# A change to a kernel

A Trainium2 kernel in raw Bass. Each change is traced through the code before it is run; then its result is given, and at the end why.

## The inputs

The reference program's inputs, by name, type and shape:

~~~text
L0_attn_x: float32 [8, 1024, 512]
L0_attn_time_decay: float32 [512]
L0_attn_time_first: float32 [512]
L0_attn_time_mix_k: float32 [1, 1, 512]
L0_attn_time_mix_v: float32 [1, 1, 512]
L0_attn_time_mix_r: float32 [1, 1, 512]
L0_attn_Wk: float32 [512, 512]
L0_attn_Wv: float32 [512, 512]
L0_attn_Wr: float32 [512, 512]
L0_attn_Wo: float32 [512, 512]
L0_ffn_scores: float32 [2048, 8]
L0_ffn_expert_weights: float32 [2048, 2]
L0_ffn_top_experts: int32 [2048, 2]
L0_ffn_w1: float32 [512, 4096]
L0_ffn_w2: float32 [4096, 512]
L0_c: float32 [8, 512]
L0_wmod: float32 [512, 3072]
~~~

## The kernel

This version passes the check below. Parts that the changes do not touch are left out, as marked.

~~~python
import math
from contextlib import ExitStack
import concourse.bass as bass
from concourse import mybir
P = 128
F32 = mybir.dt.float32
F32R = mybir.dt.float32r
ALU = mybir.AluOpType
ACT = mybir.ActivationFunctionType
EPS = 1e-5
LN_EXP_SET = 6
NEG_HUGE = -1e38
GATE_FLOOR = 0.25
LOG_CAP = 34 * math.log(2.0)
R_FLOOR = -29.0
LOG_SCALE = 1.375 * 2.0 ** -20
B, T, C = 8, 1024, 512
CT = C // P
ST = 512
# ... lines 20 to 31 left out
MK, MV, MR, MO = range(4)
SPLIT = 3
SCALE1, SHIFT1, SCALE2, SHIFT2 = range(4)
def network(nc, io, per, scratch, out):
    with ExitStack() as ctx:
        def sb(name, shape, dt=F32):
            return ctx.enter_context(nc.sbuf_tensor(name, shape, dt))
        def sem(name):
            return ctx.enter_context(nc.semaphore(name))
# ... lines 41 to 51 left out
        xres = sb("xres", [P, TT_, C])
# ... lines 53 to 57 left out
        kp, er = kp_er[:, 0], kp_er[:, 1]
# ... lines 59 to 82 left out
        per["wT_hi"] = sb("wT_hi", [P, SPLIT, CT, C], F32R)
        per["wT_lo"] = sb("wT_lo", [P, SPLIT, CT, C], F32R)
# ... lines 85 to 108 left out
        f_gate = at("ffn_gate", [P, PAIRS, C], w_at + 44 * KB)
# ... lines 110 to 113 left out
        w2raw = at("w2raw", [P, FT, C], whole_at + 15 * KB)
        w2_hi = at("w2_hi", [P, FT, C], whole_at + 19 * KB, F32R)
        w2_lo = [at("w2_lo_first", [P, C], gate_at, F32R), w2_lo_second]
        y_rest = at("y_rest", [P, TOKT - TT_, C], mix_at)
# ... lines 118 to 121 left out
        hq_hi = [at(f"hq_hi{q}", [P, FT, 2, ST], h_hi_at[q], F32R) for q in range(2)]
        proj = [ctx.enter_context(nc.psum_tensor(f"proj{m}", [P, 2, ST], F32)) for m in range(3)]
        misc = ctx.enter_context(nc.psum_tensor("misc", [P, 2, ST], F32))
        up = [proj[0][:, 0], proj[0][:, 1], proj[1][:, 0], proj[1][:, 1]]
# ... lines 126 to 131 stand in the diff
        wmod1 = whole[:, 0:2].rearrange("p m c t -> p (m c t)").rearrange("p (k n) -> p k n", k=CT)
        wmod_gb = xres
        mod_rows = ha[0:B, 0:2, :]
        gate_rows, gate_abs = xres[0:B, 0:2, :], xres[0:B, 2:4, :]
        pair1 = state[:, 1].rearrange("p a i t -> p (a i t)")
        wmod_ga = pair1[:, 506:506 + CT * C].rearrange("p (k n) -> p k n", k=CT)
        silu_exp, silu_den, silu_rec = (
            pair1[:, i * CT * B:(i + 1) * CT * B].rearrange("p (c b) -> p c b", c=CT) for i in range(3))
        siluT = per["siluT"]
        chan_ps = misc[:, 0, 0:5 * CT]
        cT_ps = misc[:, 1, 0:CT * B].rearrange("p (k b) -> p k b", k=CT)
        wmod2 = xin[:].rearrange("p h t c -> p (h t) c").rearrange("p (k q) c -> p k q c", k=CT)
        mod2_ps = misc[:, 0, 0:2 * CT * B].rearrange("p (q c b) -> p q c b", q=2, c=CT)
        mod1_ps = proj[1][:, 0, 0:2 * CT * B].rearrange("p (q c b) -> p q c b", q=2, c=CT)
# ... lines 146 to 156 stand in the diff
        const_ready = sem("const_ready")
        decay_ready = sem("decay_ready")
        cT_in_psum = sem("cT_in_psum")
        c_exp_ready = sem("c_exp_ready")
        silu_step = sem("silu_step")
        mod_rows_in_psum = sem("mod_rows_in_psum")
        mod_rows_ready = sem("mod_rows_ready")
        mod1_in_psum = sem("mod1_in_psum")
        mod1_ready = sem("mod1_ready")
        gates_in_psum = sem("gates_in_psum")
        gates_taken = sem("gates_taken")
# ... lines 168 to 173 left out
        wt_hi_ready = sem("wt_hi_ready")
        wt_hi_copied = sem("wt_hi_copied")
        wt_lo_ready = sem("wt_lo_ready")
# ... lines 177 to 292 left out
        def _(sp):
            def load_w1(g, q, static):
                at = slice(g, g + 1) if static else bass.ds(g, 1)
                for i, first in ((0, A11), (1, A21)):
                    sp.dma_start(w1q[q][:, first:first + 2].rearrange("p j k f -> p (j k) f"),
                                 w1_rows[at, i].rearrange("o p k f -> (o p) k f")).then_inc(w1_loaded[q], 16)
            def load_w2(g, static):
                at = slice(g, g + 1) if static else bass.ds(g, 1)
                sp.dma_start(w2raw[:], w2_rows[at].rearrange("o p f n -> (o p) f n")).then_inc(w2_loaded, 16)
            def load_y(c):
                dest = y_rest[:, 4 * c - 4:4 * c] if c else y_first[:]
                sp.dma_start(dest, rows[:, 4 * c:4 * c + 4]).then_inc(f_x_loaded[c], 16)
            def load_x(b, h):
                s = b * 2 + h
                sp.dma_start(xin[:, h], x_rows[bass.ds(s, 1)].rearrange("o p t c -> (o p) t c")
                             ).then_inc(x_loaded[h], 16)
            def load_gate(b):
                sp.dma_start(gate[:], scratch["gates"][0, bass.ds(b, 1), :].to_broadcast([P, C])
                             ).then_inc(gate_loaded, 16)
            def residual(step, half, second):
# ... lines 313 to 330 stand in the diff
                for h in range(2):
                    s = b * 2 + h
                    if first and h == 1:
                        sp.wait_ge(gate_rows_ready, 1)
                        sp.dma_start(scratch["gates"].rearrange("g b c -> b g c"), gate_rows).then_inc(gates_stored, 16)
                        sp.wait_ge(gates_stored, 16)
                        load_gate(b)
                    if not first and h == 1:
                        sp.wait_ge(res_ready, b * 8)
                        load_gate(b)
                    if left > h:
                        sp.wait_ge(xnT_in_psum, s * 4 + 8)
                        load_x(b + 1 + h, 1 - h)
                    if left == 0 and h == 0:
                        sp.wait_ge(xnT_in_psum, STEPS * 4)
                        sp.dma_start(wmod2.rearrange("p k q c -> p k (q c)"), wmod_rows[:, :, 3 * C:5 * C]
# ... lines 347 to 349 left out
                    if left == 0 and h == 0:
                        for half in range(2):
                            sp.wait_ge(out_stored[half], NTOK // ST * 16)
                        for half in range(2):
                            sp.wait_ge(mix_added[half], (STEPS - 1) * 16)
# ... lines 355 to 362 left out
            sp.wait_ge(mod2_in_psum, 1)
            load_w1(0, 0, True)
            sp.wait_ge(in_psum[0], STEPS * 2)
            load_y(1)
            sp.wait_ge(in_psum[1], STEPS * 2)
            load_y(2)
            sp.wait_ge(in_psum[2], STEPS * 2)
# ... lines 370 to 372 left out
            sp.dma_start(ew[:], io["ew"].rearrange("(n p) k -> p n k", p=P)).then_inc(ew_loaded, 16)
            sp.wait_ge(w2lo_ready, 2)
            load_w2(1, True)
            with sp.Fori(1, GROUPS // 2) as it:
                for j in range(2):
                    g = it * 2 + j
                    sp.wait_ge(p4_in_psum, g * 2 - 2)
                    load_w1(g, j, False)
                    sp.wait_ge(w2lo_ready, g * 2)
                    load_w2(g, False)
            sp.wait_ge(p4_in_psum, QUADS - 2)
            for b in range(PAIRS):
                sp.dma_start(f_gate[:, b], per["gates"][1, b:b + 1, :].to_broadcast([P, C])).then_inc(gates_loaded, 16)
            sp.dma_start(x1[:], rows[:, LATE:TOKT]).then_inc(x1_loaded, 16)
            for t in range(TT_):
                sp.wait_ge(sum_ready, t + 1)
                sp.dma_start(rows[:, LATE + t], y[LATE + t]).then_inc(final_stored, 16)
            sp.wait_ge(final_stored, TT_ * 16)
# ... lines 391 to 396 stand in the diff
            pool.memset(per["log_cap"][:], LOG_CAP).then_inc(eps_ready, 1)
            pool.wait_ge(ident_zero, 1)
            pool.affine_select(out=per["ident"][:], in_=per["ident"][:], compare_op=ALU.not_equal, fill=1.0, base=0,
                               pattern=[[-1, P]], channel_multiplier=1).then_inc(ident_ready, 1)
            def add_states(u, p, q, old):
# ... lines 402 to 406 left out
                pool.dma_start(num[:, q], st[:, 1, :, 0:ST], accum_op=ALU.add).then_inc(num_added, 16)
            def add_shifted_products(s):
                for c in range(0, CT, 2):
                    pool.wait_ge(mixprod_ready, s * 12 + 8 + c + 2)
                    pool.wait_ge(shiftprod_ready, s * 4 + c + 2)
                    pool.dma_start(mix[2][:, c:c + 2], y_first[:, c:c + 2], accum_op=ALU.add).then_inc(mix_added[c // 2], 16)
# ... lines 413 to 427 left out
            pool.wait_ge(x_copied[1], B * 16)
            for t in range(TT_):
                pool.wait_ge(res_ready, step * 4 + t + 1)
                pool.dma_start(out_rows[step, :, t], xres[:, t], accum_op=ALU.add).then_inc(out_stored[t // 2], 16)
            for half in range(2):
                pool.wait_ge(out_stored[half], (step + 2) * 16)
            for n in range(LATE):
                pool.wait_ge(scaled_ready, n + 1)
                pool.dma_start(rows[:, n], y[n], accum_op=ALU.add).then_inc(out_added, 16)
            pool.wait_ge(out_added, LATE * 16)
        @block.scalar
        def _(act):
            def chunk_rstd(c):
# ... lines 441 to 444 left out
                nc.scalar.activation(f_rstd[:, ts], f_lnv[:, ts], ACT.Exp, scale=-0.5).then_inc(f_rstd_ready, 1)
# ... lines 446 to 465 left out
            def x_leading(p, slot):
# ... lines 467 to 477 left out
                nc.scalar.activation(xq_hi[p][:, slot], xq[p][source], ACT.Copy).then_inc(xhi_ready, 1)
            def w1_leading(g, q, old):
# ... lines 480 to 482 left out
                for a, z in ((A22, S1), (S1, S4 + 1)):
                    nc.scalar.activation(w1q_hi[q][:, a - 1:z - 1], w1q[q][:, a:z], ACT.Copy).then_inc(w1hi_ready, 1)
            def w2_leading(g, dest):
                act.wait_ge(w2_loaded, g * 16 + 16)
                for f in range(FT):
                    nc.scalar.activation(dest[:, f], w2raw[:, f], ACT.Copy).then_inc(w2hi_ready, 1)
            def take_p1(n, q, old):
# ... lines 490 to 494 left out
                nc.scalar.activation(hq[q][:, 0, 0], up[0], ACT.Copy).then_inc(p1_taken, 1)
            def gelu(n, q, which, new_q0=False, new_q1=False):
# ... lines 497 to 503 left out
                    for half in range(2):
                        act.wait_ge(out_stored[half], STEPS * 16 + 16)
                nc.scalar.activation(hq_hi[q][:, i, l], hq[q][:, i, l], ACT.Copy).then_inc(hhi_ready, 1)
# ... lines 507 to 513 stand in the diff
            def rstd_of(s):
                act.wait_ge(mv_ready, s * 4 + 4)
                nc.scalar.activation(lnv[:], mv[:, :, 1], ACT.Ln, bias=per["eps"][:, 0:1]).then_inc(lnv_ready, 1)
                act.wait_ge(lnv_ready, s + 1)
                nc.scalar.activation(rstd[:], lnv[:], ACT.Exp, scale=-0.5).then_inc(rstd_ready, 1)
# ... lines 519 to 523 left out
            def modulate(s, b, cs, first_step):
                act.wait_ge(mod_ready, b + 1)
                act.wait_ge(shift_ready, s + 1)
                if not first_step:
                    act.wait_ge(mixsum_ready, s * 8)
                    act.wait_ge(shiftprod_ready, s * 4)
                for c in cs:
                    act.wait_ge(xnT_in_psum, s * 4 + c + 1)
                    nc.scalar.activation(hT[:, c, 1:ST + 1], misc[:, c % 2], ACT.Identity,
                                         bias=mod[:, SHIFT1, c:c + 1], scale=mod[:, SCALE1, c:c + 1]
                                         ).then_inc(hT_ready, 1)
            def mixprods(s, m, cs, old):
                if old:
                    act.wait_ge(in_psum[m], s * 2)
                for c in cs:
                    if m == 0:
                        act.wait_ge(hT_ready, s * 4 + c + 1)
                    nc.scalar.activation(mix[m][:, c], hT[:, c, 1:ST + 1], ACT.Copy,
                                         scale=per["chan"][:, m, c:c + 1]).then_inc(mixprod_ready, 1)
            def shifted_products(s, old):
                if old:
                    act.wait_ge(in_psum[2], s * 2)
                for k in range(0, CT, 2):
                    if old:
                        act.wait_ge(mix_added[k // 2], s * 16)
                    for c in range(k, k + 2):
                        nc.scalar.activation(mix[2][:, c], hT[:, c, 1:ST + 1], ACT.Copy,
                                             scale=per["chan"][:, 2, c:c + 1]).then_inc(mixprod_ready, 1)
                    for c in range(k, k + 2):
                        nc.scalar.activation(y_first[:, c], hT[:, c, 0:ST], ACT.Copy,
                                             scale=per["one_less_mix"][:, 2, c:c + 1]).then_inc(shiftprod_ready, 1)
            def mix_leading(s, m, by_dma=False):
                for k in range(0, CT, 2):
                    if by_dma:
                        act.wait_ge(mix_added[k // 2], s * 16 + 16)
                    else:
                        act.wait_ge(mixsum_ready, s * 8 + 4 * m + k + 2)
                    nc.scalar.activation(mix_hi[:, m, k:k + 2], mix[m][:, k:k + 2], ACT.Copy).then_inc(mixhi_ready, 1)
            def evacuate_r(u, old):
# ... lines 563 to 565 left out
                nc.scalar.activation(er, proj[2][:], ACT.Relu, bias=per["r_floor"][:, 0:1]).then_inc(r_taken, 1)
                act.wait_ge(r_taken, u + 1)
                nc.scalar.activation(er, er, ACT.Exp, bias=per["r_floor"][:, 0:1], scale=-1.0).then_inc(er_ready, 1)
            def state_weights(u, p):
# ... lines 570 to 577 left out
                nc.scalar.activation(e1[:], e1[:], ACT.Exp, scale=-1.0).then_inc(e1_ready, 1)
                act.wait_ge(ha_arg, u * 2 + 2)
                nc.scalar.activation(ha[:], ha[:], ACT.Exp, scale=-1.0).then_inc(ha_ready, 1)
            def output_weight(u, p, q, old):
                if old:
                    act.wait_ge(y_ready, u - 1)
                for i in range(2):
                    c = 2 * p + i
                    nc.scalar.activation(gw[:, q, i], kp[:, i], ACT.Relu, bias=per["cap_less_u"][:, c:c + 1],
                                         scale=-1.0).then_inc(gw_arg, 1)
                act.wait_ge(gw_arg, u * 2 + 2)
                nc.scalar.activation(gw[:, q], gw[:, q], ACT.Exp, bias=per["log_cap"][:, 0:1], scale=-1.0
# ... lines 590 to 593 left out
            def inverse(u, q):
                act.wait_ge(log_ready, u + 1)
                nc.scalar.activation(gw[:, q], gw[:, q], ACT.Exp, bias=per["log_shift"][:, 0:1], scale=-1.0
                                     ).then_inc(inv_ready, 1)
            act.add_instruction(mybir.InstLoadActFuncSet(name=nc.get_next_instruction_name(),
# ... lines 599 to 631 stand in the diff
                    u = b * 4 + 2 * h
                    ahead = not (last and h == 1)
                    nb = b + h
                    behind = not (first and h == 0)
                    if ahead:
                        modulate(s + 1, nb, range(CT), False)
                        mixprods(s + 1, 0, range(CT), True)
                    if last and h == 1:
                        chunk_modulate(0, range(0, 2))
                    evacuate_r(u, behind)
                    if ahead:
                        mix_leading(s + 1, 0)
# ... lines 644 to 648 left out
                    output_weight(u + 1, 1, 1, behind)
                    if not behind:
# ... lines 651 to 654 left out
                        x_leading(0, B21)
                        w1_leading(0, 0, False)
                    if ahead:
                        mixprods(s + 1, 1, range(CT), True)
                    if not behind:
                        output_weights(2)
                        output_weights(3)
                    if not last:
                        rstd_of(s + 2)
                    elif h == 0:
                        chunk_rstd(0)
                        chunk_normalise(0)
                    if not last:
                        shifted_products(s + 1, True)
                    evacuate_r(u + 1, True)
                    if ahead:
                        mix_leading(s + 1, 1)
                    log_den(u + 1, 1)
                    inverse(u + 1, 1)
                    if not last:
                        normalise(s + 2, h)
                    if ahead:
                        if last:
                            mixprods(s + 1, 2, range(CT), True)
                        if not last:
                            mix_leading(s + 1, 2, True)
                        state_weights(u + 2, 0)
                        if last:
                            mix_leading(s + 1, 2)
# ... lines 684 to 733 left out
        def _(pe):
# ... lines 735 to 741 left out
            def first_p1(n, p, q, g, old, new_x):
# ... lines 743 to 745 left out
                if new_x:
                    pe.wait_ge(xlo_ready, 7 * p + X_ORDER.index(B11) + 1)
                    pe.wait_ge(xT_ready, 8)
                product(0, A11, B11, p, q).then_inc(p1_in_psum, 1)
            def first_p6(n, p, q, old, new_x):
                if old:
                    pe.wait_ge(c12_ready, n)
                if new_x:
                    pe.wait_ge(xlo_ready, 7 * p + X_ORDER.index(T2) + 1)
                product(1, S2, T2, p, q).then_inc(p6_in_psum, 1)
            def first_p5(n, p, q, old, new_x):
                if old:
                    pe.wait_ge(c21_ready, n)
                if new_x:
                    pe.wait_ge(xlo_ready, 7 * p + X_ORDER.index(T1) + 1)
# ... lines 761 to 763 left out
            def first_p7(n, p, q, old, new_x):
# ... lines 765 to 767 left out
                if new_x:
                    pe.wait_ge(xlo_ready, 7 * p + X_ORDER.index(T3) + 1)
                product(3, S3, T3, p, q).then_inc(p7_in_psum, 1)
            def first_p2(n, p, q, new_x):
                pe.wait_ge(p1_taken, n + 1)
                if new_x:
                    pe.wait_ge(xlo_ready, 7 * p + X_ORDER.index(B21) + 1)
                product(0, A12, B21, p, q).then_inc(p2_in_psum, 1)
            def first_p34(n, p, q, new_x):
                pe.wait_ge(u_ready, n + 1)
                if new_x:
                    pe.wait_ge(xlo_ready, 7 * p + X_ORDER.index(B22) + 1)
                product(1, S4, B22, p, q).then_inc(p3_in_psum, 1)
                pe.wait_ge(u5_ready, n + 1)
                if new_x:
                    pe.wait_ge(xlo_ready, 7 * p + X_ORDER.index(N4) + 1)
# ... lines 784 to 823 left out
            def transposes(s, h, cs, old):
                pe.wait_ge(xn_ready, s * 4 + 4)
                for c in cs:
                    if c >= 2:
                        pe.wait_ge(hT_ready, s * 4 + c - 1)
                    elif old:
                        pe.wait_ge(res_ready, s * 4 - 8)
                    for t in range(TT_):
                        last = nc.tensor.transpose(misc[:, c % 2, t * P:(t + 1) * P], xin[:, h, t, c * P:(c + 1) * P],
                                                   per["ident"][:])
                    last.then_inc(xnT_in_psum, 1)
# ... lines 835 to 857 left out
            def out_project(s, b, h, ts, ahead):
                pe.wait_ge(y_ready, s * 2 + 2)
                for t in ts:
                    if t >= 2:
                        pe.wait_ge(res_ready, s * 4 + t - 1)
                    elif ahead:
# ... lines 864 to 867 left out
                    for c in range(CT):
                        last = nc.tensor.matmul(misc[:, t % 2], yT[:, h, c, t * P:(t + 1) * P],
                                                per["wT"][:, MO - SPLIT, c],
                                                start=(c == 0), stop=(c == CT - 1))
                    last.then_inc(o_in_psum, 1)
# ... lines 873 to 883 stand in the diff
                pe.wait_ge(w_loaded[MO], 16)
                for c in cs:
                    if c < 2:
                        pe.wait_ge(hT_ready, 7 + c)
                    else:
                        pe.wait_ge(wo_ready, c - 1)
                    for t in range(CT):
# ... lines 891 to 896 stand in the diff
                                            stop=(k == CT - 1))
                return last
            def second_modulation():
# ... lines 900 to 906 left out
                last.then_inc(mod2_in_psum, 1)
            def gates(g):
                pe.wait_ge(hT_ready, 3 + g)
# ... lines 910 to 954 stand in the diff
                    s = b * 2 + h
                    u = b * 4 + 2 * h
                    ahead = not (last and h == 1)
                    behind = not (first and h == 0)
# ... lines 959 to 962 left out
                    if behind:
                        out_project(s - 1, b - 1 + h, 1 - h, range(0, 2), ahead)
                    else:
                        transpose_output_weights(range(0, 2))
                    if ahead:
                        project(s + 1, 1 - h, 0, u + 2, range(0, 1), True)
                    if behind:
                        out_project(s - 1, b - 1 + h, 1 - h, range(2, 4), ahead)
# ... lines 971 to 1010 left out
            def turn(it, first, last):
                for j in range(4):
# ... lines 1013 to 1015 left out
                    before = n - 1
# ... lines 1017 to 1031 left out
        def _(dve):
# ... lines 1033 to 1059 left out
            def chunk_neg_mean_rstd(c):
# ... lines 1061 to 1063 left out
                nc.vector.scalar_tensor_tensor(out=f_nmr[:, ts], in0=f_mv[:, ts, 0], scalar=-1.0, in1=f_rstd[:, ts],
                                               op0=ALU.mult, op1=ALU.mult).then_inc(f_nmr_ready, 1)
# ... lines 1066 to 1070 left out
            def x_sums(p):
                dve.wait_ge(xT_ready, 8 * p + 8)
                dve.wait_ge(xlo_ready, 7 * p + X_ORDER.index(B21) + 1)
# ... lines 1074 to 1078 left out
            def x_rest(p, slot):
                if p == 0 and slot in (B11, B21):
                    dve.wait_ge(in_psum[0 if slot == B11 else 1], STEPS * 2)
                dve.wait_ge(xhi_ready, 7 * p + X_ORDER.index(slot) + 1)
# ... lines 1083 to 1085 left out
            def u_sum(n, q):
                dve.wait_ge(p1_taken, n + 1)
                dve.wait_ge(p6_in_psum, n + 1)
                nc.vector.tensor_tensor(hq[q][:, 1, 0], up[1], hq[q][:, 0, 0], ALU.add).then_inc(u_ready, 1)
            def u5_sum(n, q):
                dve.wait_ge(u_ready, n + 1)
                dve.wait_ge(p5_in_psum, n + 1)
                nc.vector.tensor_tensor(hq[q][:, 0, 1], up[2], hq[q][:, 1, 0], ALU.add).then_inc(u5_ready, 1)
            def p7_sums(n, q):
                dve.wait_ge(u5_ready, n + 1)
                dve.wait_ge(p7_in_psum, n + 1)
                nc.vector.tensor_tensor(hq[q][:, 1, 1], up[3], hq[q][:, 0, 1], ALU.add).then_inc(c22_ready, 1)
                nc.vector.tensor_tensor(hq[q][:, 1, 0], up[3], hq[q][:, 1, 0], ALU.add).then_inc(u7_ready, 1)
            def c11_sum(n, q):
                dve.wait_ge(p2_in_psum, n + 1)
                nc.vector.tensor_tensor(hq[q][:, 0, 0], up[0], hq[q][:, 0, 0], ALU.add).then_inc(c11_ready, 1)
            def c12_sum(n, q):
                dve.wait_ge(p3_in_psum, n + 1)
                nc.vector.tensor_tensor(hq[q][:, 0, 1], up[1], hq[q][:, 0, 1], ALU.add).then_inc(c12_ready, 1)
            def c21_sum(n, q):
                dve.wait_ge(p4_in_psum, n + 1)
                dve.wait_ge(u7_ready, n + 1)
                nc.vector.tensor_tensor(hq[q][:, 1, 0], up[2], hq[q][:, 1, 0], ALU.add).then_inc(c21_ready, 1)
# ... lines 1109 to 1113 left out
            def accumulate(n, p, t, old, since=None):
# ... lines 1115 to 1121 left out
                nc.vector.tensor_tensor(y[tile], down[t % 4], y[tile], ALU.add).then_inc(f_y_ready, 1)
            def scale(n, p, t):
                dve.wait_ge(f_y_ready, n * 8 + t + 1)
                tile = p * 8 + t
                nc.vector.scalar_tensor_tensor(out=y[tile], in0=y[tile], scalar=wsum[:, tile:tile + 1],
                                               in1=f_gate[:, p], op0=ALU.mult, op1=ALU.mult).then_inc(scaled_ready, 1)
            def early_finish(t):
                tile = LATE + t
                dve.wait_ge(f_y_ready, (QUADS - 2) * 8 + TT_ + t + 1)
                nc.vector.scalar_tensor_tensor(out=y[tile], in0=y[tile], scalar=wsum[:, tile:tile + 1],
                                               in1=f_gate[:, 1], op0=ALU.mult, op1=ALU.mult).then_inc(early_scaled, 1)
            def early_residual(t):
                dve.wait_ge(early_scaled, t + 1)
                dve.wait_ge(x1_loaded, 16)
                nc.vector.tensor_tensor(y[LATE + t], y[LATE + t], x1[:, t], ALU.add).then_inc(early_sum, 1)
            def last_finish(t):
                tile = LATE + t
                dve.wait_ge(y_in_psum, QUADS * 8 - TT_ + t + 1)
                nc.vector.scalar_tensor_tensor(out=x1[:, t], in0=down[t], scalar=wsum[:, tile:tile + 1],
                                               in1=f_gate[:, 1], op0=ALU.mult, op1=ALU.mult).then_inc(last_scaled, 1)
                dve.wait_ge(last_scaled, t + 1)
                dve.wait_ge(early_sum, TT_)
                nc.vector.tensor_tensor(y[tile], y[tile], x1[:, t], ALU.add).then_inc(sum_ready, 1)
# ... lines 1145 to 1153 left out
            def neg_mean_rstd(s, old):
# ... lines 1155 to 1158 left out
                nc.vector.scalar_tensor_tensor(out=nmr[:], in0=mv[:, :, 0], scalar=-1.0, in1=rstd[:],
                                               op0=ALU.mult, op1=ALU.mult).then_inc(nmr_ready, 1)
# ... lines 1161 to 1174 left out
            def add_shifted(s, m, cs):
                for c in cs:
                    if m == 0 and c == 0:
                        dve.wait_ge(shift_ready, s + 1)
                    dve.wait_ge(mixprod_ready, s * 12 + 4 * m + c + 1)
                    nc.vector.scalar_tensor_tensor(out=mix[m][:, c], in0=hT[:, c, 0:ST],
                                                   scalar=per["one_less_mix"][:, m, c:c + 1], in1=mix[m][:, c],
                                                   op0=ALU.mult, op1=ALU.add).then_inc(mixsum_ready, 1)
            def mix_rest(s, m, ks):
                for k in ks:
                    dve.wait_ge(mixhi_ready, s * 2 * SPLIT + 2 * m + k // 2 + 1)
                    nc.vector.tensor_tensor(mix_lo[:, m, k:k + 2], mix[m][:, k:k + 2], mix_hi[:, m, k:k + 2],
                                            ALU.subtract).then_inc(mixlo_ready, 1)
# ... lines 1188 to 1195 left out
            def running_max(u, p):
# ... lines 1197 to 1205 left out
                nc.vector.tensor_tensor(kp[:], proj[0][:], st[:, 0, :, 0:ST], ALU.subtract).then_inc(kp_ready, 1)
            def denominator_states(u, p):
# ... lines 1208 to 1210 left out
                for i in range(2):
                    nc.vector.tensor_tensor_scan(st[:, 2, i, 1:ST + 1], e1[:, i], ha[:, i], st[:, 2, i, 0:1],
                                                 ALU.mult, ALU.add).then_inc(den_state, 1)
            def weighted_values(u, q):
                dve.wait_ge(in_psum[1], u + 1)
                dve.wait_ge(den_state, u * 2 + 2)
                nc.vector.tensor_tensor(ha[:], ha[:], proj[1][:], ALU.mult).then_inc(e2v_ready, 1)
                dve.wait_ge(gw_ready, u + 1)
                nc.vector.tensor_tensor(num[:, q], gw[:, q], proj[1][:], ALU.mult).then_inc(n2_ready, 1)
            def numerator_states(u, p):
                st = state[:, p]
                dve.wait_ge(e2v_ready, u + 1)
                for i in range(2):
                    nc.vector.tensor_tensor_scan(st[:, 1, i, 1:ST + 1], e1[:, i], ha[:, i], st[:, 1, i, 0:1],
                                                 ALU.mult, ALU.add).then_inc(num_state, 1)
            def denominator(u, p, q):
                dve.wait_ge(n2_ready, u + 1)
                nc.vector.tensor_tensor(gw[:, q], gw[:, q], state[:, p, 2, :, 0:ST], ALU.add).then_inc(den_ready, 1)
            def full_denominator(u, q):
                dve.wait_ge(er_ready, u + 1)
                dve.wait_ge(den_ready, u + 1)
                nc.vector.scalar_tensor_tensor(out=gw[:, q], in0=er, scalar=1.0, in1=gw[:, q], op0=ALU.add,
                                               op1=ALU.mult).then_inc(full_den_ready, 1)
            def output(u, p, q, h, s, wait_free):
# ... lines 1235 to 1238 left out
                nc.vector.tensor_tensor(yT[:, h, 2 * p:2 * p + 2], num[:, q], gw[:, q], ALU.mult).then_inc(y_ready, 1)
            def residual(step, b, ts, old):
                dve.wait_ge(gate_loaded, b * 16 + 16)
                for t in ts:
                    dve.wait_ge(o_in_psum, step * 4 + t + 1)
                    if old and t % 2 == 0:
                        dve.wait_ge(out_stored[t // 2], step * 16)
                    nc.vector.tensor_tensor(xres[:, t], misc[:, t % 2], gate[:], ALU.mult).then_inc(res_ready, 1)
            def low_weights(m, cs, both=False):
# ... lines 1248 to 1287 stand in the diff
            dve.wait_ge(bn_ready, 4)
# ... lines 1289 to 1318 stand in the diff
                for h in range(2):
                    s = b * 2 + h
                    u = b * 4 + 2 * h
                    ahead = not (last and h == 1)
                    behind = not (first and h == 0)
                    if ahead:
# ... lines 1325 to 1331 left out
                    if behind:
                        output(u - 1, 1, 1, 1 - h, s - 1, False)
                    if ahead:
                        add_shifted(s + 1, 0, range(CT))
# ... lines 1336 to 1340 left out
                    if ahead:
                        mix_rest(s + 1, 0, (0, 2))
                    output(u, 0, 0, h, s, not first)
                    if not last:
                        stats(s + 2, h, b * 16 + 32, range(2, TT_), True)
                        dve.wait_ge(bn_ready, s * 4 + 12)
                    elif h == 0:
                        chunk_stats(0)
                    else:
                        w1_sums(0, 0)
                    denominator_states(u + 1, 1)
                    if not last:
                        aggregate()
                    weighted_values(u + 1, 1)
                    if not last:
                        neg_mean_rstd(s + 2, True)
                    if last and h == 0:
                        chunk_neg_mean_rstd(0)
                    numerator_states(u + 1, 1)
                    denominator(u + 1, 1, 1)
                    if behind:
                        residual(s - 1, b - 1 + h, range(0, 2), not first)
                    if ahead:
                        add_shifted(s + 1, 1, range(CT))
                    full_denominator(u + 1, 1)
                    if ahead:
                        state_start(u + 2, 0, 1 - h)
                        mix_rest(s + 1, 1, (0, 2))
                        running_max(u + 2, 0)
                    if last and h == 1:
                        chunk_stats(1)
                        chunk_neg_mean_rstd(1)
                    if behind:
                        residual(s - 1, b - 1 + h, range(2, 4), not first)
                    else:
                        gates()
                    if ahead and last:
                        add_shifted(s + 1, 2, range(CT))
                    if not ahead:
                        output(u + 1, 1, 1, h, s, not first)
                    if ahead:
                        mix_rest(s + 1, 2, (0, 2))
# ... lines 1383 to 1437 left out
            nc.vector.tensor_tensor(wsum[:], ew[:, :, 0], ew[:, :, 1], ALU.add).then_inc(wsum_ready, 1)
# ... lines 1439 to 1488 left out
def adaln_rwkv_ffn(nc, io, out):
    with ExitStack() as ctx:
        def sb(name, shape, dt=F32):
            return ctx.enter_context(nc.sbuf_tensor(name, shape, dt))
        scratch = {"gates": nc.dram_tensor("gates", (2, B, C), F32, kind="Internal").ap()}
        per = {
            "ident": sb("ident", [P, P]),
            "eps": sb("eps", [P, 1]),
            "r_floor": sb("r_floor", [P, 1]),
            "log_shift": sb("log_shift", [P, 1]),
            "log_cap": sb("log_cap", [P, 1]),
            "cap_less_u": sb("cap_less_u", [P, CT]),
            "chan": sb("chan", [P, 5, CT]),
            "one_less_mix": sb("one_less_mix", [P, 3, CT]),
            "neg_w": sb("neg_w", [P, CT]),
# ... lines 1504 to 1514 left out
def kernel(**inputs):
# ... lines 1516 to 1520 left out
    arrays, io = {}, {}
    for name, short in _INS.items():
# ... lines 1523 to 1528 left out
        io[short] = nc.dram_tensor(f"in_{short}", a.shape, _mybir.dt.from_np(a.dtype), kind="ExternalInput").ap()
# ... lines 1530 to 1533 left out
~~~

## The check

Each version is built for the chip and then run in the instruction-level simulator with its race detector on. The run must end, and the outputs must be finite and agree with the reference within bounds. A version can fail by a data race, a semaphore race, a deadlock, NaN or inf, wrong values, a read of memory that it has not written, or a refusal by the build. The simulator fills memory that was never written with NaN and refuses most reads of bytes that still belong to an earlier tile. The race detector takes semaphore waits and drains, with what follows from them, as order. Queue order serves between TensorE's matmuls and transposes, except in the row-tile case below; on another engine it does not order a compute instruction's write after an earlier compute instruction's read, whatever the distance. It also counts as data races, when nothing orders them, two engines on one PSUM bank and 32-partition quadrant, reads included; two matmuls from different row tiles of one tiling mode into one bank and quadrant; and two Pool instructions in which different Q7 cores both read or both write the same 16 partitions, the cores being counted from each operand's start partition. A wait on an engine's compute instruction covers its earlier compute instructions. Most reads of SBUF or PSUM bytes last written under another tensor's name are refused, padding included.

## Change 1, to the kernel above

~~~diff
--- before.py
+++ after.py
@@ -126,6 +126,10 @@
         down = [proj[2][:, 0], proj[2][:, 1], misc[:, 0], misc[:, 1]]
         def xT_bank(c, k):
             return (misc[:, (k + 1) % 2], up[k % 2], down[k % 2], down[k % 2])[c]
+        LOW_ORDER = ((MK, 0), (MK, 2), (MK, 3), (MK, 1), (MV, 2), (MV, 0),
+                     (MV, 3), (MV, 1), (MR, 0), (MR, 1), (MR, 2), (MR, 3))
+        def wt_bank(m, c):
+            return proj[2][:, c] if c < 2 else (proj[0], proj[1], proj[2])[m][:, c - 2]
         c_in = gate[0:B, :]
         chan_rows = state_bufs[0:5 * CT, 0, 0, 0:P]
         w_raw = [t[:].rearrange("p a b c -> p (a b) c") for t in (gw, num)] + [yT[:, 0], yT[:, 1]]
@@ -146,11 +150,12 @@
         c_loaded = sem("c_loaded")
         chan_loaded = sem("chan_loaded")
         w_loaded = [sem(f"w_loaded{m}") for m in range(4)]
-        wmod1_loaded = sem("wmod1_loaded")
+        wmod1_loaded = [sem("wmod1_scale_loaded"), sem("wmod1_shift_loaded")]
         wmod_ga_loaded = sem("wmod_ga_loaded")
         wmod_gb_loaded = sem("wmod_gb_loaded")
         ident_zero = sem("ident_zero")
         ident_ready = sem("ident_ready")
+        warm_ready = sem("warm_ready")
         eps_ready = sem("eps_ready")
         chan_in_psum = sem("chan_in_psum")
         chan_ready = sem("chan_ready")
@@ -313,18 +318,23 @@
                 if second:
                     sp.wait_ge(out_stored[1], step * 16)
                 sp.dma_start(out_tokens[bass.ds(step, 1)], x_tokens[bass.ds(step, 1)]).then_inc(x_copied[half], 16)
+            wmod_rows = io["wmod"].rearrange("(k p) n -> p k n", p=P)
+            def load_weights(m, name):
+                sp.dma_start(w_raw[m], io[name].rearrange("(t p) c -> p t c", p=P)).then_inc(w_loaded[m], 16)
+            sp.dma_start(c_in, io["c"]).then_inc(c_loaded, 16)
+            sp.dma_start(wmod1[:, :, C:2 * C], wmod_rows[:, :, C:2 * C]).then_inc(wmod1_loaded[SCALE1], 16)
             load_x(0, 0)
-            sp.dma_start(c_in, io["c"]).then_inc(c_loaded, 16)
+            sp.dma_start(wmod1[:, :, 0:C], wmod_rows[:, :, 0:C]).then_inc(wmod1_loaded[SHIFT1], 16)
             for i, name in enumerate(("mix_k", "mix_v", "mix_r", "decay", "first")):
                 sp.dma_start(chan_rows[i * CT:(i + 1) * CT, :], io[name].rearrange("(c p) -> c p", p=P)
                              ).then_inc(chan_loaded, 16)
-            wmod_rows = io["wmod"].rearrange("(k p) n -> p k n", p=P)
-            sp.dma_start(wmod1, wmod_rows[:, :, 0:2 * C]).then_inc(wmod1_loaded, 16)
-            for m, name in enumerate(("Wk", "Wv", "Wr", "Wo")):
-                sp.dma_start(w_raw[m], io[name].rearrange("(t p) c -> p t c", p=P)).then_inc(w_loaded[m], 16)
+            load_weights(MK, "Wk")
+            load_weights(MV, "Wv")
+            load_weights(MR, "Wr")
+            load_x(0, 1)
             sp.dma_start(wmod_ga, wmod_rows[:, :, 2 * C:3 * C]).then_inc(wmod_ga_loaded, 16)
             sp.dma_start(wmod_gb[:], wmod_rows[:, :, 5 * C:6 * C]).then_inc(wmod_gb_loaded, 16)
-            load_x(0, 1)
+            load_weights(MO, "Wo")
             sp.wait_ge(xnT_in_psum, 4)
             load_x(1, 0)
             def batch(b, first, left):
@@ -391,6 +401,7 @@
         @block.gpsimd
         def _(pool):
             pool.memset(per["ident"][:], 0.0).then_inc(ident_zero, 1)
+            pool.memset(kp[:, 0], 0.0).then_inc(warm_ready, 1)
             pool.memset(per["eps"][:], EPS).then_inc(eps_ready, 1)
             pool.memset(per["r_floor"][:], -R_FLOOR).then_inc(eps_ready, 1)
             pool.memset(per["log_shift"][:], math.log(LOG_SCALE)).then_inc(eps_ready, 1)
@@ -507,7 +518,10 @@
             def transposed_weights(m, cs):
                 for c in cs:
                     act.wait_ge(wt_in_psum, 4 * m + c + 1)
-                    nc.scalar.activation(per["wT_hi"][:, m, c, :], proj[2][:, c % 2], ACT.Copy).then_inc(wt_hi_ready, 1)
+                    nc.scalar.activation(per["wT_hi"][:, m, c, :], wt_bank(m, c), ACT.Copy).then_inc(wt_hi_ready, 1)
+            def gates_copied(g):
+                act.wait_ge(gates_in_psum, g + 1)
+                nc.scalar.activation(gate_abs[:, g], misc[0:B, g], ACT.Copy).then_inc(gates_taken, 1)
             def output_weights(c):
                 act.wait_ge(wo_in_psum, c + 1)
                 nc.scalar.activation(per["wT"][:, MO - SPLIT, c, :], misc[:, c % 2], ACT.Copy).then_inc(wo_ready, 1)
@@ -599,33 +613,34 @@
                                                          act_func_set_id=LN_EXP_SET, ins=[], outs=[]))
             act.wait_ge(cT_in_psum, 1)
             nc.scalar.activation(silu_exp[:], cT_ps, ACT.Exp, scale=-1.0).then_inc(c_exp_ready, 1)
-            act.wait_ge(chan_ready, 1)
-            nc.scalar.activation(per["neg_w"][:], per["chan"][:, 3, :], ACT.Exp).then_inc(decay_ready, 1)
+            act.wait_ge(mod_rows_in_psum, 1)
+            nc.scalar.activation(mod_rows[:, 0], proj[1][0:B, 0], ACT.Copy).then_inc(mod_rows_ready, 1)
             act.wait_ge(eps_ready, 4)
             rstd_of(0)
             normalise(0, 0)
-            transposed_weights(0, range(0, 2))
-            act.wait_ge(mod_rows_in_psum, 1)
-            nc.scalar.activation(mod_rows[:, 0], proj[1][0:B, 0], ACT.Copy).then_inc(mod_rows_ready, 1)
-            modulate(0, 0, range(CT), True)
-            mixprods(0, 0, range(CT), False)
-            transposed_weights(1, range(0, 2))
+            act.wait_ge(chan_ready, 1)
+            nc.scalar.activation(per["neg_w"][:], per["chan"][:, 3, :], ACT.Exp).then_inc(decay_ready, 1)
+            transposed_weights(0, range(0, 1))
+            for c in range(CT):
+                modulate(0, 0, (c,), True)
+                mixprods(0, 0, (c,), False)
+            transposed_weights(0, range(1, 2))
             mix_leading(0, 0)
+            transposed_weights(1, range(0, 1))
             mixprods(0, 1, range(CT), False)
-            transposed_weights(1, range(2, 3))
+            transposed_weights(1, range(1, 2))
             mix_leading(0, 1)
             act.wait_ge(const_ready, 3)
             shifted_products(0, False)
-            transposed_weights(1, range(3, 4))
             transposed_weights(2, range(0, 2))
             state_weights(0, 0)
+            rstd_of(1)
             transposed_weights(2, range(2, CT))
-            rstd_of(1)
             mix_leading(0, 2, True)
             normalise(1, 1)
             output_weight(0, 0, 0, False)
-            act.wait_ge(gates_in_psum, 2)
-            nc.scalar.activation(gate_abs, misc[0:B], ACT.Copy).then_inc(gates_taken, 1)
+            gates_copied(0)
+            gates_copied(1)
             def batch(b, first, last):
                 for h in range(2):
                     s = b * 2 + h
@@ -873,11 +888,14 @@
             def transpose_weights(m, cs=range(CT)):
                 pe.wait_ge(w_loaded[m], 16)
                 for c in cs:
-                    before = 4 * m + c - 2
-                    if before >= 0:
-                        pe.wait_ge(wt_lo_ready, before + 1)
+                    if m == MV and c >= 2:
+                        pe.wait_ge(mod1_ready, 2)
+                    elif m == MR and c >= 2:
+                        pe.wait_ge(wt_lo_ready, LOW_ORDER.index((MR, c - 2)) + 1)
+                    elif m:
+                        pe.wait_ge(wt_lo_ready, LOW_ORDER.index((m - 1, c)) + 1)
                     for t in range(CT):
-                        last = nc.tensor.transpose(proj[2][:, c % 2, t * P:(t + 1) * P],
+                        last = nc.tensor.transpose(wt_bank(m, c)[:, t * P:(t + 1) * P],
                                                    w_raw[m][:, t, c * P:(c + 1) * P], per["ident"][:])
                     last.then_inc(wt_in_psum, 1)
             def transpose_output_weights(cs):
@@ -891,6 +909,9 @@
                         last = nc.tensor.transpose(misc[:, c % 2, t * P:(t + 1) * P],
                                                    w_raw[MO][:, t, c * P:(c + 1) * P], per["ident"][:])
                     last.then_inc(wo_in_psum, 1)
+            def keep_warm(times):
+                for _ in range(times):
+                    nc.tensor.matmul(proj[0][:, 0], per["ident"][:], kp[:, 0], start=True, stop=True)
             def modulation(dest, w, col):
                 for k in range(CT):
                     last = nc.tensor.matmul(dest, siluT[:, k, :], w[:, k, col * C:(col + 1) * C], start=(k == 0),
@@ -910,45 +931,47 @@
                 pe.wait_ge((wmod_ga_loaded, wmod_gb_loaded)[g], 16)
                 modulation(misc[0:B, g], (wmod_ga, wmod_gb)[g], 0).then_inc(gates_in_psum, 1)
             pe.wait_ge(ident_ready, 1)
-            pe.wait_ge(chan_loaded, 80)
-            nc.tensor.transpose(chan_ps, chan_rows, per["ident"][0:5 * CT, 0:5 * CT]).then_inc(chan_in_psum, 1)
+            pe.wait_ge(warm_ready, 1)
+            keep_warm(1)
             pe.wait_ge(c_loaded, 16)
             for k in range(CT):
                 last = nc.tensor.transpose(cT_ps[:, k, :], c_in[:, k * P:(k + 1) * P], per["ident"][0:B, 0:B])
             last.then_inc(cT_in_psum, 1)
+            keep_warm(2)
             pe.wait_ge(silu_step, 3)
-            pe.wait_ge(wmod1_loaded, 16)
+            pe.wait_ge(wmod1_loaded[SCALE1], 16)
             modulation(proj[1][0:B, SCALE1], wmod1, 1).then_inc(mod_rows_in_psum, 1)
-            transpose_weights(MK, range(0, 2))
+            pe.wait_ge(wmod1_loaded[SHIFT1], 16)
             modulation(proj[1][0:B, SHIFT1], wmod1, 0).then_inc(mod_rows_in_psum, 1)
-            pe.wait_ge(chan_ready, 1)
-            transposes(0, 0, range(0, 2), False)
+            pe.wait_ge(chan_loaded, 80)
+            nc.tensor.transpose(chan_ps, chan_rows, per["ident"][0:5 * CT, 0:5 * CT]).then_inc(chan_in_psum, 1)
+            transpose_weights(MK, range(0, 1))
             pe.wait_ge(mod_rows_ready, 2)
             for q in range(2):
                 for c in range(CT):
                     last = nc.tensor.transpose(mod1_ps[:, q, c, :], mod_rows[:, q, c * P:(c + 1) * P],
                                                per["ident"][0:B, 0:B])
             last.then_inc(mod1_in_psum, 1)
+            pe.wait_ge(chan_ready, 1)
+            transposes(0, 0, range(0, 2), False)
+            transpose_weights(MK, range(1, 2))
+            transposes(0, 0, range(2, 3), False)
             transpose_weights(MK, range(2, 3))
-            transposes(0, 0, range(2, 3), False)
+            transposes(0, 0, range(3, 4), False)
             transpose_weights(MK, range(3, 4))
-            transposes(0, 0, range(3, 4), False)
-            transpose_weights(MV, range(0, 2))
-            gates(0)
-            transpose_weights(MV, range(2, 3))
+            transpose_weights(MV)
             pe.wait_ge(wt_lo_ready, 4)
             project(0, 0, 0, 0, range(0, 1), False)
-            transpose_weights(MV, range(3, 4))
-            transpose_weights(MR, range(0, 1))
-            pe.wait_ge(mod1_ready, 2)
+            transpose_weights(MR, range(0, 2))
             pe.wait_ge(wt_lo_ready, 8)
             project(0, 0, 0, 0, range(1, 2), False)
-            transpose_weights(MR, range(1, 4))
+            transpose_weights(MR, range(2, 4))
+            gates(0)
             project(0, 0, 1, 1, range(0, 1), True)
             gates(1)
             pe.wait_ge(wt_lo_ready, 12)
             project(0, 0, 0, 0, range(2, 3), False)
-            pe.wait_ge(gates_taken, 1)
+            pe.wait_ge(gates_taken, 2)
             transposes(1, 1, range(0, 4), False)
             def batch(b, first, last):
                 for h in range(2):
@@ -1248,40 +1271,31 @@
                 for c in cs:
                     if both:
                         dve.wait_ge(wt_in_psum, 4 * m + c + 1)
-                        nc.vector.tensor_copy(per["wT_hi"][:, m, c, :], proj[2][:, c % 2]).then_inc(wt_hi_copied, 1)
-                        dve.wait_ge(wt_hi_copied, c - 1)
+                        nc.vector.tensor_copy(per["wT_hi"][:, m, c, :], wt_bank(m, c)).then_inc(wt_hi_copied, 1)
+                        dve.wait_ge(wt_hi_copied, 2 * m + c - 1)
                     else:
-                        dve.wait_ge(wt_hi_ready, 4 * m + c + 1 - (2 if m else 0))
-                    nc.vector.tensor_tensor(per["wT_lo"][:, m, c, :], proj[2][:, c % 2], per["wT_hi"][:, m, c, :],
+                        dve.wait_ge(wt_hi_ready, min(2 * m, 4) + c + 1)
+                    nc.vector.tensor_tensor(per["wT_lo"][:, m, c, :], wt_bank(m, c), per["wT_hi"][:, m, c, :],
                                             ALU.subtract).then_inc(wt_lo_ready, 1)
             def modulation_rows(ps, first_row, done):
                 for q in range(2):
                     nc.vector.tensor_scalar(per["modT"][:, :, first_row + q, :].rearrange("p b c -> p c b"), ps[:, q],
                                             1.0 - q, None, ALU.add).then_inc(done, 1)
-            dve.wait_ge(chan_in_psum, 1)
-            nc.vector.tensor_copy(per["chan"][:].rearrange("p i c -> p (i c)"), chan_ps).then_inc(chan_ready, 1)
             dve.wait_ge(c_exp_ready, 1)
             nc.vector.tensor_scalar(silu_den[:], silu_exp[:], 1.0, None, ALU.add).then_inc(silu_step, 1)
             dve.wait_ge(silu_step, 1)
             nc.vector.reciprocal(silu_rec[:], silu_den[:]).then_inc(silu_step, 1)
             dve.wait_ge(silu_step, 2)
             nc.vector.tensor_tensor(siluT[:], cT_ps, silu_rec[:], ALU.mult).then_inc(silu_step, 1)
-            dve.wait_ge(chan_ready, 1)
-            nc.vector.tensor_scalar(per["one_less_mix"][:], per["chan"][:, 0:3, :], -1.0, 1.0, ALU.mult, ALU.add
-                                    ).then_inc(const_ready, 1)
-            nc.vector.tensor_scalar(per["cap_less_u"][:], per["chan"][:, 4, :], -1.0, LOG_CAP, ALU.mult, ALU.add
-                                    ).then_inc(const_ready, 1)
-            dve.wait_ge(decay_ready, 1)
-            nc.vector.tensor_scalar(per["w"][:], per["neg_w"][:], -1.0, None, ALU.mult).then_inc(const_ready, 1)
             def gates():
-                dve.wait_ge(gates_taken, 1)
+                dve.wait_ge(gates_taken, 2)
                 nc.vector.tensor_scalar(gate_rows, gate_abs, 0.0, 2.0, ALU.is_ge, ALU.mult).then_inc(gates_taken, 1)
-                dve.wait_ge(gates_taken, 2)
+                dve.wait_ge(gates_taken, 3)
                 nc.vector.scalar_tensor_tensor(out=gate_abs, in0=gate_abs, scalar=-1.0, in1=gate_abs,
                                                op0=ALU.mult, op1=ALU.max).then_inc(gates_taken, 1)
-                dve.wait_ge(gates_taken, 3)
+                dve.wait_ge(gates_taken, 4)
                 nc.vector.tensor_scalar(gate_abs, gate_abs, GATE_FLOOR, None, ALU.max).then_inc(gates_taken, 1)
-                dve.wait_ge(gates_taken, 4)
+                dve.wait_ge(gates_taken, 5)
                 nc.vector.scalar_tensor_tensor(out=gate_rows, in0=gate_rows, scalar=1.0, in1=gate_abs,
                                                op0=ALU.subtract, op1=ALU.mult).then_inc(gate_rows_ready, 1)
             stats(0, 0, 16, range(TT_), False)
@@ -1289,30 +1303,42 @@
             shift(0, 0, True)
             aggregate()
             neg_mean_rstd(0, False)
-            low_weights(0, range(0, 2))
             dve.wait_ge(mod_rows_in_psum, 2)
             nc.vector.tensor_copy(mod_rows[:, 1], proj[1][0:B, 1]).then_inc(mod_rows_ready, 1)
+            dve.wait_ge(chan_in_psum, 1)
+            nc.vector.tensor_copy(per["chan"][:].rearrange("p i c -> p (i c)"), chan_ps).then_inc(chan_ready, 1)
+            dve.wait_ge(chan_ready, 1)
+            nc.vector.tensor_scalar(per["one_less_mix"][:], per["chan"][:, 0:3, :], -1.0, 1.0, ALU.mult, ALU.add
+                                    ).then_inc(const_ready, 1)
+            nc.vector.tensor_scalar(per["cap_less_u"][:], per["chan"][:, 4, :], -1.0, LOG_CAP, ALU.mult, ALU.add
+                                    ).then_inc(const_ready, 1)
             dve.wait_ge(mod1_in_psum, 1)
             modulation_rows(mod1_ps, SCALE1, mod1_ready)
             dve.wait_ge(mod1_ready, 2)
             batch_mod(0, False)
-            low_weights(0, range(2, CT), both=True)
+            dve.wait_ge(decay_ready, 1)
+            nc.vector.tensor_scalar(per["w"][:], per["neg_w"][:], -1.0, None, ALU.mult).then_inc(const_ready, 1)
+            low_weights(0, range(0, 1))
             dve.wait_ge(const_ready, 3)
-            add_shifted(0, 0, range(CT))
+            low_weights(0, range(2, 3), both=True)
+            add_shifted(0, 0, range(0, 2))
+            low_weights(0, range(3, 4), both=True)
+            add_shifted(0, 0, range(2, 4))
+            low_weights(0, range(1, 2))
+            low_weights(1, range(2, 3), both=True)
+            mix_rest(0, 0, (0, 2))
             low_weights(1, range(0, 1))
-            mix_rest(0, 0, (0, 2))
+            low_weights(1, range(3, 4), both=True)
+            add_shifted(0, 1, range(CT))
             low_weights(1, range(1, 2))
-            add_shifted(0, 1, range(CT))
-            low_weights(1, range(2, 3))
             mix_rest(0, 1, (0, 2))
-            low_weights(1, range(3, 4))
+            low_weights(2, range(0, 2))
             state_start(0, 0, 0)
             running_max(0, 0)
-            low_weights(2, range(0, 2))
             stats(1, 1, 16, range(TT_), True)
-            low_weights(2, range(2, 4))
             dve.wait_ge(bn_ready, 8)
             aggregate()
+            low_weights(2, range(2, 4))
             neg_mean_rstd(1, True)
             mix_rest(0, 2, (0, 2))
             def batch(b, first, last):
~~~

### Trace

1. Hunks, in the diff's order.
   - 126: adds `LOW_ORDER` and `wt_bank`. Weight transposes with c<2 go to `proj[2][:, c]`; c≥2 go to `proj[0]`, `proj[1]` or `proj[2]` for MK, MV, MR.
   - 146: `wmod1_loaded` becomes two semaphores; `warm_ready` is new.
   - 313: SP loads are reordered and wmod1 is loaded in two halves.
   - 391: Pool memsets `kp[:, 0]`.
   - 507: ACT reads `wt_bank`; new `gates_copied(g)` writes `gate_abs[:, g]` from `misc[0:B, g]`.
   - 599: ACT's prologue is reordered and the gate copy is split in two.
   - 873, 891, 910: PE waits come from `LOW_ORDER`, `keep_warm` is added, the prologue is reordered.
   - 1248, 1289: DVE low-weight counts, gate counts and order change.

2. Does `wmod1` load the right columns? The scale semaphore is index 0 (SCALE1) and covers `C:2 * C`; `modulation(..., wmod1, 1)` reads columns C to 2C after it. The shift half is 0 to C, and column 0 is read after `wmod1_loaded[SHIFT1]`. Both match.

3. Is `keep_warm` legal and fed? It reads `ident` after `ident_ready` and `kp[:, 0]` ([P, ST], 512 columns, one bank) after `warm_ready`, and writes `proj[0][:, 0]` with start and stop. The next writer of that bank is MK's c=2 transpose, also on PE and over the full rows, so queue order serves. DVE's later write of `kp` in `running_max` reads `proj[0]`, whose contents come from a later PE projection; its exact wait line is left out.

4. Low-weight counts. DVE's order is MK0, MK2, MK3, MK1, MV2, MV0, MV3, MV1, MR0..3, which equals `LOW_ORDER`. ACT's `wt_hi_ready` values are MK0=1, MK1=2, MV0=3, MV1=4, MR0..3=5..8. DVE waits on `min(2 * m, 4) + c + 1`: 1, 2, 3, 4, 5..8. They agree. The `both` copies are MK2, MK3, MV2, MV3, with counts 1 to 4; `2 * m + c - 1` gives 1, 2, 3, 4. They agree too.

5. Are the PSUM banks reused safely? MV0 into `proj[2][:, 0]` waits for `wt_lo_ready` 1 (MK0 finished). MV1 waits for 4 (MK1). MV2 and MV3 go into `proj[1]` and wait for `mod1_ready` 2, which follows DVE's reads of `mod1_ps`; the row copies out of `proj[1]` ended before `mod_rows_ready` 2. MR0 waits for 6, MR1 for 8, MR2 for 9, MR3 for 10. Projection m=0 waits for 4, past MK2 and MK3; m=1 waits for 8, past MV3; m=2 waits for 12. For misc, the chan transpose in bank 0 is read before `chan_ready`, which PE waits for before `transposes(0, 0, ...)`; cT in bank 1 is read before `silu_step` 3. These close.

6. Is there a wait cycle in the prologue? PE's MV1 needs MK1's low part, DVE needs `wt_hi_ready` 2, and ACT gives that after its four modulates. The last modulate needs `xnT_in_psum` 4, issued by PE ahead of MK3. DVE's waits for `wt_in_psum` 3 and 4 (MK2, MK3) are met in between. ACT's `rstd_of(1)` needs `mv_ready` 8; DVE's second `aggregate()` stands before `low_weights(2, range(2, 4))`, which needs ACT's next copies. PE's MR2 needs only 9. No cycle shows in the printed lines.

7. Gate counting. ACT increments `gates_taken` twice, giving 2. DVE waits for 2, then 3, 4, 5 after each of its own steps. PE's `pe.wait_ge(gates_taken, 2)` precedes the overwriting of both misc banks by `transposes(1, 1, ...)`. The counts hold. `gates(0)` and `gates(1)` wait for `hT_ready` 3 and 4, so misc banks 0 and 1 have been drained by ACT.

8. The destination of the split copy. `gate_abs` is `xres[0:B, 2:4, :]`, so `gate_abs[:, 0]` is `xres[0:8, 2, :]`. But `wmod_gb = xres`, the weight that `gates(1)` consumes: `modulation(misc[0:B, g], (wmod_ga, wmod_gb)[g], 0)` reads `w[:, k, 0:C]` for k=0..3. At k=2 that is `xres[:, 2, :]` on all 128 partitions, partitions 0 to 7 included.

   Does the copy of gate 0 wait for that read? `act.wait_ge(gates_in_psum, g + 1)` at g=0 asks for 1, which is `gates(0)` alone. The removed code had `act.wait_ge(gates_in_psum, 2)` before its single copy, which covered the read.

9. Could something else order it? On PE, `gates(0)` is followed by `project(0, 0, 1, 1, range(0, 1), True)` and only then `gates(1)`, which may also sit waiting for `wmod_gb_loaded`. ACT before `gates_copied(0)` has `mix_leading(0, 2, True)`, `normalise(1, 1)` and `output_weight(0, 0, 0, False)`. The printed waits there are on `mix_added` (Pool) and `gw_arg` (ACT). What PE issues after `gates(1)` is projection m=2 for unit 0, then the transposes of `xin[:, 1]`, which themselves need `normalise(1, 1)`. The wait of `normalise` is left out, but the inputs of `normalise` and `output_weight` are xin statistics and `kp`, and unit 0's `kp` needs only projection m=0, already earlier on PE. Nothing gives ACT the completion of `gates(1)`.

   The same copy is unordered against the DMA filling `wmod_gb[:]`: only PE's `gates(1)` is printed waiting for `wmod_gb_loaded`. So ACT's write conflicts with PE's read and with the DMA's write of the same bytes. The Trainium skill's architecture page says that engines run in parallel and meet only through semaphores.

10. Does `gates_copied(1)` have the same trouble? It waits for `gates_in_psum` 2, after which `gates(1)` has read all of xres. Only the g=0 copy is exposed. If the copy did run first, the second gate would also come out wrong, but the missing order is what the detector meets first.

11. Weighing. Banks, low-weight counts and wait chains hold. The one fault is ACT's write of `xres[0:8, 2, :]` after `gates_in_psum` 1, while `gates(1)` still has to read those bytes as `wmod_gb` row k=2. No printed wait orders the pair on any schedule, so the forecast is a data race in SBUF.

Verdict before the run: it fails with a data race (chance of passing: 4 in 100).

### Result

The version failed with a data race.

~~~text
RaceCondition: Single-core race (core 0)
WRITE(xres) without proper synchronization with prior op READ(xres) which is PE instruction #167, but this WRITE is only synchronized with PE instructions through #140.
Prior Instruction I-2058 :  PE Matmult out=[dt.float32@misc_set+512:[[1024, 8], [1, 512]]] in=[dt.float32@xres_set+1024:[[2048, 128], [1, 512]], dt.float32@siluT_set+16:[[32, 128], [1, 8]]] start_tensor_calc=False stop_tensor_calc=False tile_size=(128, 32) tile_position=(0, 0) 
Current Instruction I-724 : ACT Activation wait:S[gates_in_psum]>=1 out=[dt.float32@xres_set+1024:[[2048, 8], [1, 512]]] in=[dt.float32@misc_set:[[1024, 8], [1, 512]], 0, 1, 0] func=ActivationFunctionType.Copy  update:S[gates_taken]++1
~~~

## Trying a fix

Step 8 found it. The message's write is `gates_copied(0)` after `gates_in_psum` 1, into `xres` from element 1024, which is row 2. The read, PE #167, is the k=2 matmul of `gates(1)`, while ACT is ordered only through #140. Both copies must wait for 2.

~~~diff
--- before.py
+++ after.py
@@ -521,5 +521,5 @@
                     nc.scalar.activation(per["wT_hi"][:, m, c, :], wt_bank(m, c), ACT.Copy).then_inc(wt_hi_ready, 1)
             def gates_copied(g):
-                act.wait_ge(gates_in_psum, g + 1)
+                act.wait_ge(gates_in_psum, 2)
                 nc.scalar.activation(gate_abs[:, g], misc[0:B, g], ACT.Copy).then_inc(gates_taken, 1)
             def output_weights(c):
~~~

A count of 2 puts both copies after `gates(1)`, and through PE's wait for `wmod_gb_loaded` after the DMA too. The removed single copy waited for the same count at the same point, so a deadlock is unlikely; the `gates_taken` counts stay. The remaining risk is a hidden fault: `gates(0)` now reads `wmod_ga`, inside `state[:, 1]`, later than before, and the waits of the first writers there are mostly left out. Chance of passing: 88 in 100.

The patched version passed the check.

The pass confirms that the wait for 2 closes the race, and no later fault showed; the patched version was not run on a chip. The patch cures the fault. It gives up the overlap of gate 0's copy with `gates(1)`, but keeps the two copies. The forecast's doubt about the first writers of `state[:, 1]` rested on left-out lines, and the check reported nothing there. No other place to mend shows in the printed lines.

## Why change 1 failed

Only a semaphore orders two engines, from the architecture page of the Trainium skill. Before the change, the single copy's wait for `gates_in_psum` 2 protected these bytes, since that increment sits on the last matmul of `gates(1)`. A chip would be harmed too: if ACT arrives first, `gates(1)` multiplies by gate values in place of weights. That outcome was not run.

The trace in hindsight. The forecast of the trace was right, and steps 8 and 9 decided it. Step 9 rested partly on the left-out wait of `normalise`; the result settles that it does not order the pair. The conflict that it adds, the copy against the DMA into `wmod_gb[:]`, is not in the message. The patched version does not have it, since the wait for 2 follows `gates(1)`, which waits for `wmod_gb_loaded`. Step 6's no-cycle finding also leaned on unseen lines; the patched version ran to its end, which bears it out.

To carry over. When one wait and one copy are split into per-item pieces, check each piece's destination against every aliased name (here `gate_abs` and `wmod_gb`, both in `xres`) for a reader or a writer that only the old, higher wait covered.
